# A change to a kernel

A Trainium2 kernel in raw Bass. Each change is traced through the code before it is run; then its result is given, and at the end why.

## The inputs

From the reference program:

~~~python
kernel_name = 'mk_seq_postln_d1_jaxref_r8_17b564'
~~~

The reference program's inputs, by name, type and shape:

~~~text
L0_attn_x: float32 [16, 512, 128]
L0_attn_Wz: float32 [128, 256]
L0_attn_Win: float32 [128, 648]
L0_attn_Wzg: float32 [256, 512]
L0_attn_Wout: float32 [512, 128]
L0_attn_dt_bias: float32 [8]
L0_attn_A_log: float32 [8]
L0_attn_D_param: float32 [8]
L0_ffn_P_w: float32 [64, 128]
L0_ffn_U1: float32 [12, 64]
L0_ffn_U2: float32 [12, 64]
L0_ffn_U3: float32 [12, 64]
L0_ffn_W1: float32 [12, 512, 128]
L0_ffn_W2: float32 [12, 128, 512]
L0_ffn_b2: float32 [12, 128]
~~~

## The kernel

This version passes the check below. Parts that the changes do not touch are left out, as marked.

~~~python
from contextlib import ExitStack
import numpy as np
import concourse.bass as bass
from concourse import mybir
F32 = mybir.dt.float32
F32R = mybir.dt.float32r
I32 = mybir.dt.int32
U32 = mybir.dt.uint32
ALU = mybir.AluOpType
ACT = mybir.ActivationFunctionType
AX = mybir.AxisListType
P = 128
D = 128
NB, T = 16, 512
NC = T // P
H, HD, NS = 8, 64, 64
NQ = H // 2
DI = H * HD
DZ = 2 * D
NK = DZ // P
E, TOPK = 12, 3
HID = 512
NH = HID // P
NG = E * D // T
EG = E // NG
NR = 3
NX2 = NC // 2
B2ROW, B2LO = E * NC, 3 * P // 4
LN_EPS = 1e-5
LOG_EXP = "natural_log_exp_and_others"
MIX_USES = (
    [("xT", "xT", 1), ("dwT", "dw3T", 1), ("dtB", "dt_raw", 1), ("BC", "BC", 1)]
    + [(f"z{k}", "silu", k + 1) for k in range(NK)]
    + [(f"X{c}", "Xd", c + 1) for c in range(2)] + [("G", "Gm", 1), ("rates", "ends", 1), ("X2", "Xd", 3)]
    + [(f"zg{q}", "zg", q + 1) for q in range(NQ)]
    + [("X3", "Xd", 4), ("st01", "state", 2), ("st2", "state", 3)]
    + [(f"y{q}", "gated", q + 1) for q in range(NQ)]
    + [("out", "v", 1), ("lg", "lg", 1)]
)
MIX_USE = {u[0]: n for n, u in enumerate(MIX_USES)}
MIX_FIRST = (
    MIX_USES[:MIX_USE["X2"] + 1] + [("X3", "Xd", 4), ("st01", "state", 2), ("st2", "state", 3)]
    + MIX_USES[MIX_USE["st2"] + 1:]
)
START_BANK = {(0, f"zg{q}"): q for q in range(4)}
START_BANK.update({(0, f"X{c}"): c for c in range(4)})
START_BANK.update({(0, "z0"): 2, (0, "z1"): 3, (0, "lg"): 3, (0, "dwT"): 6, (1, "X2"): 0, (1, "X3"): 2, (1, "BC"): 0, (1, "dtB"): 1, (1, "z0"): 2, (1, "z1"): 3,
                   (1, "X0"): 0, (1, "X1"): 1, (1, "xT"): 4})
START_FREE = {(0, f"zg{q}"): ("Xd", 0, q + 1) for q in range(4)}
START_FREE.update({(0, "X2"): ("silu", 0, 1), (0, "X3"): ("silu", 0, 2), (0, "lg"): ("silu", 1, 2), (1, "X2"): ("Xd", 1, 1), (1, "X3"): ("silu", 1, 1), (1, "BC"): ("zg", 0, 1),
                   (1, "dtB"): ("zg", 0, 2), (1, "z0"): ("zg", 0, 3), (1, "z1"): ("zg", 0, 4),
                   (1, "X0"): ("BC", 1, 1), (1, "X1"): ("dt_raw", 1, 1)})
NX = 2
class Batch:
    def __init__(self, reg, off):
        self.reg, self.off = reg, off
    def prev(self):
        return Batch(self.reg, self.off - 1)
    def index(self):
        if self.reg is None:
            return self.off
        return self.reg + self.off if self.off else self.reg
class Product:
    def __init__(self, sem, name, n, step=1, start=0, less=0):
        self.sem, self.name, self.n, self.step, self.start, self.less = sem, name, n, step, start, less
        self.done = 0
def layer_program(nc, x, Wz, Win, Wzg, Wout, dt_bias, A_log, D_param, P_w, U1T, U2T, U3T, W1T, W2T, b2, out):
    ctx = ExitStack()
    with ctx:
        def sb(name, shape, dt=F32):
            return ctx.enter_context(nc.sbuf_tensor(name, shape, dt))
        sb("before_lines", [P, 32])
        w1_hi, w1_lo = sb("w1_hi", [P, E, HID], F32R), sb("w1_lo", [P, E, HID], F32R)
        w2_hi, w2_lo = sb("w2_hi", [P, NH, E * D], F32R), sb("w2_lo", [P, NH, E * D], F32R)
        wbc_hi, wbc_lo = sb("wbc_hi", [P, 2 * NS], F32R), sb("wbc_lo", [P, 2 * NS], F32R)
        wz_hi, wz_lo = sb("wz_hi", [P, DZ], F32R), sb("wz_lo", [P, DZ], F32R)
        wx_hi, wx_lo = sb("wx_hi", [P, DI], F32R), sb("wx_lo", [P, DI], F32R)
        wzg_hi, wzg_lo = sb("wzg_hi", [P, NK, DI], F32R), sb("wzg_lo", [P, NK, DI], F32R)
        wout = sb("wout", [P, NQ, D])
        b2_tab = sb("b2_tab", [P, NC, D], F32R)
        ident = sb("ident", [P, P])
        ident_c = ident[:, :].unsqueeze(1).to_broadcast([P, NC, P])
        strict_r = sb("strict_r", [P, P], F32R)
        x_in = sb("x_in", [P, NC, D])
        xT = sb("xT", [P, T])
        xT_hi, xT_lo = sb("xT_hi", [P, T], F32R), sb("xT_lo", [P, T], F32R)
        BT, CT = sb("BT", [P, T]), sb("CT", [P, T])
        B_tok = sb("B_tok", [P, NC, NS])
        Xd = sb("Xd", [P, NC, DI])
        Gm = sb("Gm", [P, NC, P])
        Gh = [sb(f"Gh{n}", [P, NC, P]) for n in range(2)]
        Wt = sb("Wt", [P, 2, 2 * T])
        S, St = sb("S", [P, NC - 1, NQ * HD]), sb("St", [P, NQ * HD])
        pw, ut = S[0:P_w.shape[0], 0, 0:D], S[0:P_w.shape[0], 0, D:2 * D]
        ctd = sb("ctd", [P, 2, T - P])
        dA_t, cum_t = sb("dA_t", [P, P]), sb("cum_t", [P, P])
        seg_b = [sb(f"seg_b{n}", [P, T]) for n in range(2)]
        zg = sb("zg", [P, NQ, T])
        dt_s = sb("dt_s", [P, 6, NC * H])
        silu = Wt[:, 0, :].rearrange("p (k t) -> p k t", k=NK)
        strict = zg[:, 0, 0:P]
        Xde = Wt[:, :, :].rearrange("p a b -> p (a b)")[:, 0:(NC - 1) * DI].rearrange("p (c n) -> p c n", c=NC - 1)
        rows, bias_rows = sb("rows", [P, P]), sb("bias_rows", [P, 2, P], F32R)
        row_b = [sb(f"row_b{n}", [P, T]) for n in range(2)]
        dw_dram = nc.dram_tensor("dw_rows", (E, T), F32, kind="Internal").ap()
        dA_dram = nc.dram_tensor("dA_rows", (H, T), F32, kind="Internal").ap()
        cum_dram = nc.dram_tensor("cum_rows", (H, T), F32, kind="Internal").ap()
        fbuf = sb("fbuf", [P, 4, T])
        x1 = fbuf[:, 0, :].rearrange("p (c d) -> p c d", c=NC)
# ... lines 110 to 131 left out
        total = sb("total", [P, NC * NQ])
        wbdt = sb("wbdt", [P, NS + H])
        one, one_r = sb("one", [P, 1]), sb("one_r", [P, 1], F32R)
        router = sb("router", [P, NR * E])
        iota_i, iota_e = sb("iota_i", [P, E], I32), sb("iota_e", [P, E])
        bias_b, neg_a, d_b = sb("bias_b", [P, H]), sb("neg_a", [P, H]), sb("d_b", [P, H])
        xb = [ctx.enter_context(nc.psum_tensor(f"mix_bank{n}", [P, T], F32)) for n in range(NX)]
        hb = [ctx.enter_context(nc.psum_tensor(f"exp_bank{n}", [P, T], F32)) for n in range(NH)]
        rb = ctx.enter_context(nc.psum_tensor("turn_bank", [P, T], F32))
        unit = ctx.enter_context(nc.psum_tensor("unit_bank", [P, T], F32))
        prods = {}
        def product(name, n, step=1, start=0, less=0):
            prods[name] = Product(ctx.enter_context(nc.semaphore(name)), name, n, step, start, less)
        for name, n in dict(
            ps_xT=1, xT=1, xT_lo=1, ps_dtB=1, dt_raw=1, dt_v=15, dt_s=2, dt_q=1, a_split=1, ps_BC=1, BC=1,
            ps_z=NK, tanh=NK, silu=NK, silu_hi=NK, silu_lo=NK, ps_X=NC, Xd=NC, ps_zg=NQ, zg=NQ,
            ps_dA=1, dA=1, ecum=1, ps_G=1, Gm=1, ps_ends=1, end_sum=1, ends=1, end_dt=1, Xde=NC - 1,
            ps_st=2, state=NC - 1, st_tmp=NC - 2, ctd=NQ, scan=H, G_dt=H, W=H,
            ps_yw=NQ, ps_ys=NQ, gated=NQ, ps_out=1, v=1,
            ln1_v=7, ln1_s=2, x1=1, ps_x1T=1, x1T=1, ps_lg=1, lg=1, rt_v=8, rt_s=1, dw=1, ps_dwT=1, dwT=1, dw3T=1, dw3=2,
            ps_h=E - 1, ps_h_full=NH, gelu=NH,
            gelu_hi=NH, gelu_lo=NH // 2, gelu_lo_v=NH // 2, ps_b2=1, acc=1,
            ps_y=NC * NG, comb=NC * (E + 1), ln2_v=7, ln2_s=2, o=1,
        ).items():
            product(name, n)
        product("G_skip", H, 1, 1)
        product("xw", E, less=2)
        product("xw_hi", E + 1, less=1)
        product("xw_lo", E + 1, less=1)
        for part in ("endA", "endB"):
            product(part + "_v", 7, 1, NB - 1)
            product(part + "_s", 2, 1, NB - 1)
            product(part + "_o", 1, 1, NB - 1)
            product(part + "_stored", 1, 16, NB - 1)
        product("x_in", 1, 16)
        product("stored", 1, 16)
        product("dw_out", 1, 16)
        product("rates_out", 2, 16)
        for n in range(2):
            product(f"row_in{n}", E // 2, 16, less=2 - n)
            product(f"seg_in{n}", H // 2, 16, 1)
            product(f"ctd_in{n}", NQ, 16)
        sems = {n: ctx.enter_context(nc.semaphore("set_" + n)) for n in
# ... lines 175 to 178 left out
        def wait(eng, name, b, k=None):
            p = prods[name]
            v = (b.off - p.start) * p.n * p.step + ((p.n if k is None else k) - p.less) * p.step
            seen = waited.setdefault(id(eng), {})
            if (b.reg is None and v <= 0) or seen.get(name, -10**9) >= v:
                return
            seen[name] = v
            eng.wait_ge(p.sem, v if b.reg is None else b.reg * (p.n * p.step) + v)
            if eng is SP:
                alone(SP)
        def alone(eng):
            eng.nop(nofuse=True)
        def sig(name, ins):
            p = prods[name]
            p.done += 1
            ins.then_inc(p.sem, p.step)
        def link(eng, name, b, ins, count):
            count[0] += 1
            sig(name, ins)
            wait(eng, name, b, count[0])
        def mm3(ps, pairs, start=True, stop=True, before=lambda j: None, onto=False):
            last = None
            n = len(pairs)
            for j, (s_hi, s_lo, m_hi, m_lo) in enumerate(pairs):
                before(j)
                nc.tensor.matmul(ps, s_hi, m_hi, start=start and j == 0, stop=False, skip_group_check=onto)
                nc.tensor.matmul(ps, s_hi, m_lo, start=False, stop=False, skip_group_check=onto)
                last = nc.tensor.matmul(ps, s_lo, m_hi, start=False, stop=stop and j == n - 1, skip_group_check=onto)
            return last
        def mix_number(i, use):
            n = MIX_USE[use] % NX
            return NX - 1 - n if i == 0 and use in ("BC", "dtB") else n
        def mix_bank(b, use):
            if (b.off, use) in START_BANK:
                if (b.off, use) in START_FREE:
                    name, off, k = START_FREE[b.off, use]
                    wait(nc.tensor, name, Batch(None, off), k)
                return bank_of(use, b)
            n, before = mix_number(b.off, use), None
            for i in range(max(b.off - 1, 0), b.off + 1):
                for u in MIX_USES if i else MIX_FIRST:
                    if (i, u[0]) == (b.off, use):
                        break
                    if mix_number(i, u[0]) == n and (i, u[0]) not in START_BANK and not (i < 2 and u[0] == "dwT"):
                        before = u, Batch(None, i)
            if before:
                (name, reader, k), owner = before
                wait(nc.tensor, reader, owner.prev() if name == "dwT" else owner, k)
            return xb[n]
        def last_batch(b):
            return b.reg is None and b.off == NB - 1
        def hidden(b):
            return (2, 3, 0, 1) if last_batch(b) else range(NH)
        def first(b):
            return b.reg is None and b.off == 0
        def bank_of(use, b):
            if (b.off, use) in START_BANK:
                return (hb + [rb] + xb)[START_BANK[b.off, use]]
            return xb[mix_number(b.off, use)]
        tok = lambda c: slice(c * P, (c + 1) * P)
        PE, DVE, AC, PO, SP = nc.tensor, nc.vector, nc.scalar, nc.gpsimd, nc.sync
        NCAST = 7
# ... lines 241 to 243 left out
        def round_rest(n, src, hi, lo):
            DVE.tensor_copy(hi, src).then_inc(sems["chain"], 1)
            DVE.wait_ge(sems["chain"], n)
            DVE.tensor_tensor(lo, src, hi.bitcast(F32), ALU.subtract).then_inc(sems["cast"], 1)
        def setup(eng):
# ... lines 249 to 280 left out
            if eng is DVE:
                DVE.wait_ge(sems["win"], 16)
                DVE.wait_ge(sems["pad"], 1)
                round_rest(1, st_win[:, 0:2 * NS], wbc_hi[:, :], wbc_lo[:, :])
                DVE.tensor_copy(wbdt[:, 0:NS], st_win[:, 0:NS]).then_inc(sems["wbdt"], 1)
                DVE.tensor_copy(wbdt[:, NS:NS + H], st_win[:, 2 * NS:2 * NS + H]).then_inc(sems["wbdt"], 1)
            if eng is PE:
                PE.wait_ge(sems["ident"], 2)
# ... lines 289 to 291 left out
        def setup_z(eng):
            if eng is DVE:
                DVE.wait_ge(sems["wz"], 16)
                round_rest(2, st_wz, wz_hi[:, :], wz_lo[:, :])
                round_rest(3, st_win[:, 2 * NS + H:], wx_hi[:, :], wx_lo[:, :])
            if eng is PE:
                PE.wait_ge(sems["cast"], 1)
                PE.wait_ge(sems["wbdt"], 2)
        def setup_masks(eng):
            if eng is DVE:
                DVE.wait_ge(sems["masks"], 5)
                DVE.wait_ge(sems["ident"], 2)
                DVE.tensor_copy(strict_r[:, :], strict)
                DVE.tensor_copy(one_r[:, :], one[:, :]).then_inc(sems["cast"], 1)
                DVE.tensor_copy(iota_e[:, :], iota_i[:, :]).then_inc(sems["cast"], 1)
                DVE.tensor_copy(unit[:, :].rearrange("p (c t) -> p c t", c=NC), ident_c).then_inc(sems["cast"], 1)
                DVE.wait_ge(sems["decay_par"], 48)
        def setup_zg(eng):
            if eng is AC:
                AC.wait_ge(sems["wzg"], 16)
                AC.activation(wzg_hi[:, :, :], st_wzg, ACT.Copy, scale=0.5).then_inc(sems["wzg_hi"], 1)
            if eng is DVE:
                DVE.wait_ge(sems["wzg_hi"], 1)
                DVE.scalar_tensor_tensor(wzg_lo[:, :, :], st_wzg, 0.5, wzg_hi[:, :, :].bitcast(F32),
                                         ALU.mult, ALU.subtract).then_inc(sems["cast"], 1)
                DVE.wait_ge(sems["cast"], NCAST)
        NW, RING = 2 * E, 4
        N1, NHP, LO_V, LO_E, E3 = 12, 2, (0, 1, 2, 3, 19, 20, 21, 22, 23), (2, 3), 4
        LAST_P = max(k for k in range(NW) if k not in LO_V)
# ... lines 321 to 323 left out
        def w_tile(k):
            if k < E:
                return W1T[:, k, :], w1_hi[:, k, :], w1_lo[:, k, :]
            kc, g = divmod(k - E, NG)
            cols = slice(g * T, (g + 1) * T)
            return W2T[kc * P:(kc + 1) * P, cols], w2_hi[:, kc, cols], w2_lo[:, kc, cols]
        def w_stage(k):
            if k < N1:
                return fbuf[:, k % RING, :], sems[f"ring{k % RING}"], 16 * (k // RING + 1)
            slot = late_slot[k - N1]
            return late_stage[slot], sems[f"late{slot}"], 16 * late_slot[:k - N1 + 1].count(slot)
        def w_before(k):
            if k < N1:
                return k - RING
            same = [j for j in range(N1, k) if late_slot[j - N1] == late_slot[k - N1]]
            return same[-1] if same else -1
        def on_dve(k):
            return k in LO_V
        def rests(k):
            return sum(on_dve(j) == on_dve(k) for j in range(k + 1))
        def load_w(eng, ks):
            for k in ks:
                at, landed, n = w_stage(k)
                if eng is SP:
                    old = w_before(k)
                    if old >= 0:
                        if old >= NHP:
                            SP.wait_ge(sems["w_hi"], old - NHP + 1)
                        SP.wait_ge(sems["w_lo1" if on_dve(old) else "w_lo0"], rests(old))
                        SP.wait_ge(landed, n - 16)
                    SP.dma_start(at, w_tile(k)[0]).then_inc(landed, 16)
        def split_w(eng, ks):
            for k in ks:
# ... lines 357 to 363 left out
                elif eng is AC:
                    AC.wait_ge(landed, n)
                    AC.copy(hi, at).then_inc(sems["w_hi"], 1)
                if eng is (DVE if on_dve(k) else PO):
                    if k >= NHP:
                        eng.wait_ge(sems["w_hi"], k - NHP + 1)
                    eng.tensor_tensor(lo, at, hi.bitcast(F32), ALU.subtract).then_inc(sems["w_lo1" if on_dve(k) else "w_lo0"], 1)
        def load_b2(eng):
            if eng is PO:
                wait(PO, "state", Batch(None, 0))
                PO.memset(St[:, :], 0.0).then_inc(sems["b2_zero"], 1)
            if eng is SP:
                SP.wait_ge(sems["b2_zero"], 1)
                for part in range(3):
                    for c in range(NX2):
                        at = B2ROW + (part * NX2 + c) * E
                        SP.dma_start(St[at:at + E, c * D:(c + 1) * D], b2[:, :]).then_inc(sems["b2_in"], 16)
        def split_b2():
            lo = slice(B2LO, P)
# ... lines 383 to 387 left out
            DVE.wait_ge(sems["b2_cut"], 1)
            DVE.tensor_tensor(St[lo, :], St[lo, :], both(lo)[:, 0].bitcast(F32), ALU.subtract).then_inc(sems["b2_cut"], 1)
            DVE.wait_ge(sems["b2_cut"], 2)
            for n in range(2):
                ins = DVE.tensor_copy(both(lo)[:, n], St[lo, :])
            ins.then_inc(sems["b2_cut"], 1)
        def first_weights_ready(eng, k=N1 - 1):
            if eng in (PE, DVE, AC):
                eng.wait_ge(sems["w_lo0"], rests(k))
                eng.wait_ge(sems["w_lo1"], rests(3))
                eng.wait_ge(sems["w_hi"], k + 1 - NHP)
        def second_weights_ready(eng):
            if eng in (PE, AC, DVE):
                eng.wait_ge(sems["w_lo0"], rests(LAST_P))
                eng.wait_ge(sems["w_lo1"], rests(NW - 1))
        def neg_a_ready(eng):
            if eng is AC:
                AC.wait_ge(sems["decay_par"], 48)
                AC.activation(neg_a[:, :], neg_a[:, :], ACT.Exp).then_inc(sems["alog"], 1)
            if eng is DVE:
                DVE.wait_ge(sems["alog"], 1)
                DVE.tensor_scalar(neg_a[:, :], neg_a[:, :], -1.0, None, ALU.mult).then_inc(sems["neg_a"], 1)
            if eng in (PO, DVE):
                eng.wait_ge(sems["neg_a"], 1)
        def router_product(eng):
            if eng is PE:
                PE.wait_ge(sems["small"], 16 * 4)
                PE.wait_ge(sems["pad"], 5)
                wait(PE, "Xd", Batch(None, 0), 1)
                PE.matmul(hb[0][:, 0:NR * E], pw, ut[:, 0:NR * E], start=True, stop=True).then_inc(sems["ps_r"], 1)
            if eng is DVE:
                DVE.wait_ge(sems["ps_r"], 1)
                DVE.tensor_copy(router[:, :], hb[0][:, 0:NR * E]).then_inc(sems["router"], 1)
        def mix_x(eng, b, early=False, parts=(0, 1)):
            if eng is PE:
                if early:
                    PE.wait_ge(sems["x_first"], 16)
                else:
                    wait(PE, "x_in", b)
                xs = acc if early else x_in
                ps = mix_bank(b, "xT")
                for c in range(NC):
                    last = PE.transpose(ps[:, tok(c)], xs[:, c, :], ident[:, :])
                sig("ps_xT", last)
            if eng is AC:
                wait(AC, "ps_xT", b)
                wait(AC, "ps_X" if early else "ps_yw", b.prev())
                if 0 in parts:
                    AC.copy(xT_hi[:, :], bank_of("xT", b)[:, :])
                if 1 in parts:
                    sig("xT", AC.copy(xT[:, :], bank_of("xT", b)[:, :]))
            if eng is DVE:
                wait(DVE, "xT", b)
                wait(DVE, "ps_X" if early else "ps_yw", b.prev())
                sig("xT_lo", DVE.tensor_tensor(xT_lo[:, :], xT[:, :], xT_hi[:, :].bitcast(F32), ALU.subtract))
        def mix_dt(eng, b):
            if eng is PE:
                wait(PE, "xT", b)
                ps = mix_bank(b, "dtB")
                for c in range(NC):
                    last = PE.matmul(ps[:, c * P:c * P + NS + H], xT[:, tok(c)], wbdt[:, :], start=True, stop=True)
                sig("ps_dtB", last)
            ps = bank_of("dtB", b)[:, :].rearrange("p (c n) -> p c n", c=NC)
            e, u, den, one, m, q = (dt_s[:, n, :] for n in range(6))
            flat = delta[:, :, :].rearrange("p c h -> p (c h)")
            if eng is AC:
                wait(AC, "ps_dtB", b)
                wait(AC, "ps_st", b.prev())
                AC.copy(B_tok[:, :, :], ps[:, :, 0:NS])
                wait(AC, "G_dt", b.prev())
                sig("dt_raw", AC.copy(delta[:, :, :], ps[:, :, NS:NS + H]))
        def mix_step(eng, b, on=PO, table=True, parts=(0, 1)):
# ... lines 460 to 473 left out
                def step(ins):
                    link(on, "dt_v", b, ins, n)
                    alone(on)
# ... lines 477 to 504 left out
        def mix_bc(eng, b):
            if eng is PE:
                wait(PE, "xT_lo", b)
                ps = mix_bank(b, "BC")
                sig("ps_BC", mm3(ps[:, :], [(wbc_hi[:, :], wbc_lo[:, :], xT_hi[:, :], xT_lo[:, :])]))
            if eng is AC:
                wait(AC, "ps_BC", b)
                wait(AC, "ps_G", b.prev())
                wait(AC, "ctd", b.prev())
                AC.copy(BT[0:NS, :], bank_of("BC", b)[0:NS, :])
                AC.copy(CT[0:NS, :], bank_of("BC", b)[NS:2 * NS, :])
                sig("BC", AC.copy(CT[NS:2 * NS, :], bank_of("BC", b)[NS:2 * NS, :]))
        def mix_load_next(eng, b):
            if eng is SP:
                wait(SP, "ps_xT", b)
                wait(SP, "x1", b)
                sig("x_in", SP.dma_start(x_in[:, :, :], x_rows(Batch(b.reg, b.off + 1))))
        def x_rows(b):
            return x[b.index()].rearrange("(c p) d -> p c d", p=P) if b.reg is None else \
                x[bass.ds(b.index(), 1), :, :].rearrange("o (c p) d -> p (o c) d", p=P)
        def out_rows(b):
            return out[b.index()].rearrange("(c p) d -> p c d", p=P) if b.reg is None else \
                out[bass.ds(b.index(), 1), :, :].rearrange("o (c p) d -> p (o c) d", p=P)
        def mix_z(eng, b, ks=range(NK)):
            for k in ks:
# ... lines 530 to 534 left out
                if eng is AC:
                    wait(AC, "ps_z", b, k + 1)
                    wait(AC, "ps_yw", b.prev(), NQ - 1)
                    sig("tanh", AC.activation(silu[:, k, :], bank_of(f"z{k}", b)[:, :], ACT.Tanh, scale=0.5))
                if eng is DVE:
# ... lines 540 to 542 left out
        def mix_silu_split(eng, b, on=PO, ks=range(NK)):
            for k in ks:
                if eng is AC:
                    wait(AC, "silu", b, k + 1)
                    wait(AC, "ps_y", b.prev().prev())
                    sig("silu_hi", AC.copy(sp_hi[:, k, :], silu[:, k, :]))
                if eng is on:
                    wait(on, "silu_hi", b, k + 1)
                    sig("silu_lo", on.tensor_tensor(sp_lo[:, k, :], silu[:, k, :], sp_hi[:, k, :].bitcast(F32),
                                                    ALU.subtract))
        def mix_X(eng, b, cs, on=DVE):
            for c in cs:
                if eng is PE:
                    ps = mix_bank(b, f"X{c}")
                    sig("ps_X", mm3(ps[:, :], [(xT_hi[:, tok(c)], xT_lo[:, tok(c)], wx_hi[:, :], wx_lo[:, :])]))
                if eng is on:
                    wait(on, "ps_X", b, c + 1)
                    wait(on, "ps_yw", b.prev())
                    sig("Xd", (AC.copy if on is AC else DVE.tensor_copy)(Xd[:, c, :], bank_of(f"X{c}", b)[:, :]))
        def mix_zg(eng, b, ns=range(NQ)):
            for q in ns:
                if eng is PE:
                    ps = mix_bank(b, f"zg{q}")
                    w = slice(q * P, (q + 1) * P)
                    sig("ps_zg", mm3(ps[:, :], [(wzg_hi[:, k, w], wzg_lo[:, k, w], sp_hi[:, k, :], sp_lo[:, k, :])
                                                for k in range(NK)], before=lambda k: wait(PE, "silu_lo", b, k + 1)))
                if eng is AC:
                    wait(AC, "ps_zg", b, q + 1)
                    wait(AC, "ps_out", b.prev())
                    sig("zg", AC.copy(zg[:, q, :], bank_of(f"zg{q}", b)[:, :]))
        R1 = slice(0, H * NC)
        def mix_rates(eng, b, start=True):
# ... lines 575 to 597 left out
        def rates_out(b, part):
            if part == 0:
                wait(SP, "dA", b)
                wait(SP, "scan", b.prev())
                sig("rates_out", SP.dma_start(dA_dram.rearrange("h (c t) -> (h c) t", t=P)[:, 1:P], dA_t[R1, 1:P]))
            else:
                wait(SP, "ecum", b)
                wait(SP, "ctd", b.prev())
                sig("rates_out", SP.dma_start(cum_dram.rearrange("h (c t) -> (h c) t", t=P), cum_t[R1, :]))
        def rates_back(b):
            wait(SP, "rates_out", b)
            for h in range(2):
                seg_row(b, h)
        def start_rows(eng, b):
            if eng is SP:
                start_row(b, 0)
                start_row(b, 1)
        def seg_row(b, h):
            if first(b):
                SP.dma_start(first_seg[h], dA_dram[h].partition_broadcast(P)).then_inc(sems[f"seg{h % 4}"], 16)
            else:
                sig(f"seg_in{h % 2}", SP.dma_start(seg_b[h % 2][:, :], dA_dram[h].partition_broadcast(P)))
        def start_row(b, q):
            wait(SP, "ps_ys", b if q >= 2 else b.prev(), q - 1 if q >= 2 else None)
            for j in range(2):
                sig(f"ctd_in{q % 2}", SP.dma_start(ctd[j * NS:(j + 1) * NS, q % 2, :],
                                                   cum_dram[2 * q + j, P:T].partition_broadcast(NS)))
        def mix_scores(eng, b):
            if eng is PE:
                wait(PE, "BC", b)
                ps = mix_bank(b, "G")
                for c in range(NC):
                    last = PE.matmul(ps[:, tok(c)], BT[:, tok(c)], CT[:, tok(c)], start=True, stop=True)
                sig("ps_G", last)
            if eng is AC:
                wait(AC, "ps_G", b)
                wait(AC, "G_dt", b.prev())
                sig("Gm", AC.copy(Gm[:, :, :].rearrange("p c t -> p (c t)"), bank_of("G", b)[:, :]))
        def mix_ends(eng, b):
# ... lines 637 to 642 left out
            if eng is AC:
                wait(AC, "end_sum", b)
                wait(AC, "Xde", b.prev())
                wait(AC, "state", b.prev())
                AC.activation(ends[:, :], a_sums[:, 0, 0:NC - 1, :].rearrange("p c h -> p (c h)"), ACT.Exp)
                for j in range(2):
# ... lines 649 to 652 left out
            if eng is PO:
# ... lines 654 to 658 left out
                for c in range(NC - 1):
                    wait(PO, "Xd", b, c + 1)
                    wait(PO, "silu_lo", b)
                    if b.reg is None and b.off == 1:
# ... lines 663 to 665 left out
                        ends[:, c * H:(c + 1) * H].unsqueeze(2).to_broadcast([P, H, HD]), ALU.mult))
        def mix_states(eng, b):
            N = NQ * HD
            place = (("st01", 0, 1), ("st01", N, 1), ("st2", 0, 2))
            if eng is PE:
                for c, (use, at, _) in enumerate(place):
                    if c != 1:
                        wait(PE, "Xde", b, 2 if c == 0 else 3)
                        ps = mix_bank(b, use)
                    xv = Xde[:, c, :].rearrange("p (q j n) -> p j q n", j=2, n=HD)
                    for j in range(2):
                        last = PE.matmul(ps[j * NS:(j + 1) * NS, at:at + N].rearrange("p (q n) -> p q n", n=HD),
                                         B_tok[:, c, :], xv[:, j], start=True, stop=True)
                    if c > 0:
                        sig("ps_st", last)
            if eng is DVE:
                for c, (use, at, k) in enumerate(place):
                    ps = bank_of(use, b)[:, at:at + N]
                    wait(DVE, "ps_st", b, k)
                    wait(DVE, "ps_ys", b.prev())
                    if c == 0:
                        sig("state", DVE.tensor_copy(S[:, 0, :], ps))
                    else:
                        wait(DVE, "state", b, c)
                        sig("st_tmp", DVE.tensor_tensor(
                            St[:, :].rearrange("p (q n) -> p q n", n=HD), S[:, c - 1, :].rearrange("p (q n) -> p q n", n=HD),
                            total[:, c * NQ:(c + 1) * NQ].unsqueeze(2).to_broadcast([P, NQ, HD]), ALU.mult))
                        wait(DVE, "st_tmp", b, c)
                        sig("state", DVE.tensor_tensor(S[:, c, :], St[:, :], ps, ALU.add))
        def mix_score_step(eng, b, h):
            G = Gh[h % 2]
            if eng is AC:
                wait(AC, "Gm", b)
                if h >= 2:
                    wait(AC, "W", b, h - 1)
                else:
                    wait(AC, "W", b.prev())
                for c in range(NC):
                    last = AC.activation(G[:, c, :], Gm[:, c, :], ACT.Copy, scale=delta[:, c, h:h + 1])
                sig("G_dt", last)
        def mix_score_skip(eng, b, h):
            G = Gh[h % 2]
            if eng is DVE:
                wait(DVE, "G_dt", b, h + 1)
                flat = G[:, :, :].rearrange("p c t -> p (c t)")
                sig("G_skip", DVE.scalar_tensor_tensor(flat, unit[:, :], d_b[:, h:h + 1], flat, ALU.mult, ALU.add))
# ... lines 712 to 714 left out
        def mix_decay(eng, b, h):
            q, j = divmod(h, 2)
            W = Wt[:, q % 2, j * T:(j + 1) * T]
            if eng is DVE:
                if first(b):
                    DVE.wait_ge(sems[f"seg{h % 4}"], 16 * (h // 4 + 1))
                else:
                    wait(DVE, f"seg_in{h % 2}", b, h // 2 + 1)
                wait(DVE, "ps_st", b)
                if q >= 2:
                    wait(DVE, "ps_yw", b, q - 1)
                sig("scan", DVE.tensor_tensor_scan(W, first_seg[h] if first(b) else seg_b[h % 2][:, :], unit[:, :], 0.0, ALU.mult, ALU.add))
            ahead = 4 if first(b) else 2
            if eng is SP and h + ahead < H:
                wait(SP, "scan", b, h + 1)
                if first(b) and h == 3:
                    SP.dma_start(wout[:, :, :], Wout.rearrange("(q p) n -> p q n", p=P)).then_inc(sems["wout"], 16)
                    wait(SP, "scan", b, h + 2)
                seg_row(b, h + ahead)
            if eng is PO:
                wait(PO, "scan", b, h + 1)
                wait(PO, "G_dt" if first(b) else "G_skip", b, h + 1)
                sig("W", PO.tensor_tensor(W, W, Gh[h % 2][:, :, :].rearrange("p c t -> p (c t)"), ALU.mult))
        def mix_from_start(eng, b, q):
            if eng is DVE:
                wait(DVE, f"ctd_in{q % 2}", b, 2 * (q // 2 + 1))
                wait(DVE, "BC", b)
                sig("ctd", DVE.tensor_tensor(ctd[:, q % 2, :], ctd[:, q % 2, :], CT[:, P:T], ALU.mult))
        def skip_tables(eng):
            if eng is PO:
                PO.wait_ge(sems["decay_par"], 48)
                for n in range(2):
                    PO.tensor_tensor(row_b[n][:, :].rearrange("p (h t) -> p h t", h=NC),
                                     ident_c,
                                     d_b[:, n * NC:(n + 1) * NC].unsqueeze(2).to_broadcast([P, NC, P]),
                                     ALU.mult).then_inc(sems["diag"], 1)
        def mix_y_skip(eng, b, q):
            if eng is PE:
                ps = mix_bank(b, f"y{q}")
                PE.wait_ge(sems["diag"], 2)
                wait(PE, "Xd", b)
                for c in range(NC):
                    for j in range(2):
                        h = 2 * q + j
                        PE.matmul(ps[j * HD:(j + 1) * HD, tok(c)], Xd[:, c, h * HD:(h + 1) * HD],
                                  row_b[h // NC][:, tok(h % NC)], start=(c == 0), stop=False)
        def mix_y_within(b, q, opens):
            ps = mix_bank(b, f"y{q}") if opens else bank_of(f"y{q}", b)
            wait(PE, "W", b, 2 * q + 2)
            for c in range(NC):
                for j in range(2):
                    h = 2 * q + j
                    at = j * T + c * P
                    last = PE.matmul(ps[j * HD:(j + 1) * HD, tok(c)], Xd[:, c, h * HD:(h + 1) * HD],
                                     Wt[:, q % 2, at:at + P], start=False, stop=not opens and c == NC - 1)
            sig("ps_yw", last)
        def mix_y_carried(b, q, opens):
            ps = mix_bank(b, f"y{q}") if opens else bank_of(f"y{q}", b)
            wait(PE, "state", b)
            wait(PE, "ctd", b, q + 1)
            alone(PE)
            for c in range(1, NC):
                for j in range(2):
                    n = slice(j * NS, (j + 1) * NS)
                    last = PE.matmul(ps[j * HD:(j + 1) * HD, tok(c)], S[n, c - 1, q * HD:(q + 1) * HD],
                                     ctd[n, q % 2, (c - 1) * P:c * P], start=opens and c == 1, stop=not opens and c == NC - 1)
            sig("ps_ys", last)
        def mix_y_pair(eng, b, q):
            if eng is PE:
                mix_y_carried(b, q, True)
                mix_y_carried(b, q + 1, True)
                mix_y_within(b, q, False)
                mix_y_within(b, q + 1, False)
            mix_y(eng, b, q)
            mix_y(eng, b, q + 1)
        def mix_y(eng, b, q):
            if eng is SP and q + 2 < NQ:
                start_row(b, q + 2)
            if eng is DVE:
                wait(DVE, "ps_yw", b, q + 1)
                wait(DVE, "ps_ys", b, q + 1)
                wait(DVE, "zg", b, q + 1)
                sig("gated", DVE.tensor_tensor(zg[:, q, :], bank_of(f"y{q}", b)[:, :], zg[:, q, :], ALU.mult))
# ... lines 798 to 811 left out
        def norm_stats(eng, b, pre, src, cs=range(NC)):
            veps, lnv, r0 = (nrm[:, k, cs[0]:cs[-1] + 1] for k in range(3))
            if eng is DVE:
                n = [0]
                for c in cs:
                    last = DVE.bn_stats(st6[:, c, :], src[:, c, :])
                link(DVE, pre + "_v", b, last, n)
                alone(DVE)
                for c in cs:
                    last = DVE.bn_aggr(mv[:, c, :], st6[:, c, :])
                link(DVE, pre + "_v", b, last, n)
                sig(pre + "_v", DVE.tensor_scalar(veps, mv[:, cs[0]:cs[-1] + 1, 1], LN_EPS, None, ALU.add))
        def norm_root(eng, b, pre, cs=range(NC)):
            veps, lnv, r0 = (nrm[:, k, cs[0]:cs[-1] + 1] for k in range(3))
            if eng is AC:
                wait(AC, pre + "_v", b, 3)
                sig(pre + "_s", AC.activation(lnv, veps, ACT.Ln))
                wait(AC, pre + "_s", b, 1)
                sig(pre + "_s", AC.activation(r0, lnv, ACT.Exp, scale=-0.5))
        def norm_apply(eng, b, pre, src, dst, done, before_write, cs=range(NC)):
# ... lines 832 to 846 left out
        def route_norm(eng, b):
            route_stats(eng, b)
            route_scale(eng, b)
        def route_stats(eng, b, table=True):
            if eng is DVE:
                wait(DVE, "v", b)
            norm_stats(eng, b, "ln1", x_in)
            if eng is AC and table:
                AC.preload_act_table_set(LOG_EXP)
            norm_root(eng, b, "ln1")
        def route_scale(eng, b):
            norm_apply(eng, b, "ln1", x_in, x1, "x1", lambda: wait(DVE, "acc", b.prev()))
        def route_transpose(eng, b):
            if eng is PE:
                wait(PE, "x1", b)
                wait(PE, "acc", b.prev())
                for c in range(NC):
                    last = PE.transpose(rb[:, tok(c)], x1[:, c, :], ident[:, :])
                sig("ps_x1T", last)
            if eng is AC:
                wait(AC, "ps_x1T", b)
                wait(AC, "ps_lg", b.prev())
                sig("x1T", AC.copy(x1T, rb[:, :]))
        def route_logits(eng, b, on=AC):
# ... lines 871 to 883 left out
        def route_weights(eng, b):
            NGR = NC * NR
# ... lines 886 to 929 left out
        def spread_weight(eng, b, e):
            if eng is PE:
# ... lines 932 to 934 left out
                else:
                    wait(PE, "scan", b)
                for c in range(NC):
                    last = PE.transpose(spread_bank[e][:, tok(c)], dw1_cols[:, e * NC + c:e * NC + c + 1].to_broadcast([P, P]), ident[:, :])
                last.then_inc(sems["spread"], 1)
            if eng is AC:
                AC.wait_ge(sems["spread"], e + 1)
                AC.copy(wide[0], spread_bank[e][:, :]).then_inc(sems["weight0"], 1)
        def weigh_hidden(b, hcs):
            DVE.wait_ge(sems["weight0"], 1)
            wait(DVE, "ps_h", b, 1)
            for hc in hcs:
                DVE.tensor_tensor(hb[hc][:, :], hb[hc][:, :], wide[0], ALU.mult).then_inc(sems["scaled"], 1)
        def weigh_input(b, e):
            DVE.wait_ge(sems["spread"], e + 1)
            wait(DVE, "dwr", b)
            if e == 2:
                DVE.wait_ge(sems["scaled"], NH)
            ins = DVE.tensor_tensor(wide[e % 2], spread_bank[e][:, :], x1T, ALU.mult)
            if e == 1:
                ins.then_inc(sems["xw1"], 1)
            else:
                sig("xw", ins)
        def first_split(eng, b, e):
            at, src = (e + 2) % NH, wide[1] if e else rb[:, :]
            if eng is AC:
                wait(AC, "ps_x1T", b)
                if e:
                    AC.wait_ge(sems["xw1"], 1)
                sig("xw_hi", AC.copy(sp_hi[:, at, :], src))
            if eng is DVE:
                wait(DVE, "xw_hi", b, e + 2)
                sig("xw_lo", DVE.tensor_tensor(sp_lo[:, at, :], src, sp_hi[:, at, :].bitcast(F32), ALU.subtract))
# ... lines 968 to 992 left out
        def expert_weight(b, e):
            sig(f"row_in{e % 2}", SP.dma_start(row_b[e % 2][:, :], dw_dram[e].partition_broadcast(P)))
        def expert_prep(eng, b, e):
            expert_row(eng, b, e)
            expert_split(eng, b, e)
# ... lines 998 to 1010 left out
        def in_halves(b, e):
            if last_batch(b) and e == 0:
                return xT_hi[:, :], xT_lo[:, :]
            return sp_hi[:, (e + 2) % NH, :], sp_lo[:, (e + 2) % NH, :]
        def expert_split(eng, b, e, parts=(0, 1)):
# ... lines 1016 to 1037 left out
        def expert_in(eng, b, e):
            if eng is PE:
                hi, lo = in_halves(b, e)
                wait(PE, "xw_lo", b, e + 2)
                for hc in hidden(b) if e == E - 1 else range(NH):
# ... lines 1043 to 1045 left out
                    if first(b) and e == 0:
                        wait(PE, *(("Xd", Batch(None, 1), 3), ("Xd", Batch(None, 1), 3), ("Xd", Batch(None, 1), 4), ("lg", b))[hc])
                    if first(b) and e == 1:
                        PE.wait_ge(sems["scaled"], hc + 1)
# ... lines 1050 to 1056 left out
        def expert_gelu(eng, b, part=range(NH)):
# ... lines 1058 to 1100 left out
        def expert_out(eng, b, c, gs=range(NG)):
# ... lines 1102 to 1111 left out
                    def gelu_ready(k):
                        if m == 0:
                            wait(PE, ("gelu_lo", "gelu_lo_v")[k % 2], b, k // 2 + 1)
# ... lines 1115 to 1133 left out
        def expert_norm_stats(eng, b):
            if eng is DVE:
                wait(DVE, "comb", b)
            norm_stats(eng, b, "ln2", acc)
        def expert_norm(eng, b):
            norm_apply(eng, b, "ln2", acc, acc, "o", lambda: None)
            store(eng, b)
        def store(eng, b):
            if eng is SP:
                wait(SP, "o", b)
                sig("stored", SP.dma_start(out_rows(b), acc[:, :, :]))
        def store_end(eng, b, pre, cs):
            if eng is SP:
                wait(SP, pre + "_o", b)
                cs = slice(cs[0], cs[-1] + 1)
                sig(pre + "_stored", SP.dma_start(out_rows(b)[:, cs, :], acc[:, cs, :]))
        def experts(eng, b, es, ahead):
            for e in es:
                while ahead[0] <= min(e + (3 if first(b) and e < E3 else 2), E - 1):
                    expert_prep(eng, b, ahead[0])
                    ahead[0] += 1
                expert_in(eng, b, e)
        def body(eng, b, front_next, norm_before=True):
# ... lines 1157 to 1164 left out
            elif eng is PE:
                wait(PE, "dw3T", p)
                wait(PE, "Xd", b, 4)
            if norm_before:
                expert_prep(eng, p, 1)
# ... lines 1170 to 1179 left out
            if not norm_before and eng is AC:
                wait(AC, "xw", p, 3)
                AC.copy(unit[:, :].rearrange("p (c t) -> p c t", c=NC), ident_c).then_inc(sems["unit"], 1)
            if not norm_before:
                split_w(eng, [N1 + 3])
# ... lines 1185 to 1190 left out
                    expert_prep(eng, p, 4)
                split_w(eng, [N1 + 4])
                if eng is SP:
                    wait(SP, "xw", p, 3)
                load_w(eng, [N1 + 5, N1 + 6])
                ahead = [6]
            mix_states(eng, b)
            if norm_before or eng is not AC:
                mix_score_step(eng, b, 0)
            if not norm_before:
                expert_prep(eng, p, 5)
                load_w(eng, [N1 + 7])
            experts(eng, p, [2], ahead)
            mix_score_skip(eng, b, 0)
            mix_decay(eng, b, 0)
            if norm_before or eng is not AC:
                mix_score_step(eng, b, 1)
            e = 3
            late_split = ([], [], [], [], [17], [18], [], [])
            late_load = ([], [], [], [], [20], [21], [], [])
            for q in range(NQ):
                if q < 2:
                    mix_from_start(eng, b, q)
                experts(eng, p, [e], ahead)
                if not norm_before:
                    split_w(eng, late_split[2 * q])
                    load_w(eng, late_load[2 * q])
                mix_score_skip(eng, b, 2 * q + 1)
                mix_decay(eng, b, 2 * q + 1)
                if q >= 2:
                    mix_from_start(eng, b, q)
# ... lines 1222 to 1243 left out
            if not norm_before:
                for n in range(2):
                    if eng is SP:
                        wait(SP, "scan", b, H - 1 + n)
                    load_w(eng, [NW - 2 + n])
                split_w(eng, range(LAST_P + 1, NW))
# ... lines 1250 to 1301 left out
        def keep_busy(bank, n):
            for _ in range(n):
                PE.matmul(bank[:, 0:P], ident[:, :], ident[:, :], start=True, stop=True)
# ... lines 1305 to 1586 left out
        def _(eng):
            program(SP)
        @block.tensor
        def _(eng):
            program(PE)
        @block.vector
        def _(eng):
            program(DVE)
        @block.scalar
        def _(eng):
            program(AC)
        @block.gpsimd
        def _(eng):
            program(PO)
# ... lines 1601 to 1604 left out
def kernel(L0_attn_x, L0_attn_Wz, L0_attn_Win, L0_attn_Wzg, L0_attn_Wout, L0_attn_dt_bias, L0_attn_A_log,
# ... lines 1606 to 1619 left out
    aps = [nc.dram_tensor("in_" + k, v.shape, mybir.dt.from_np(v.dtype), kind="ExternalInput").ap() for k, v in arrays.items()]
    res = nc.dram_tensor("result", (NB, T, D), F32, kind="ExternalOutput").ap()
# ... lines 1622 to 1625 left out
~~~

## The check

Each version is built for the chip and then run in the instruction-level simulator with its race detector on. The run must end, and the outputs must be finite and agree with the reference within bounds. A version can fail by a data race, a semaphore race, a deadlock, NaN or inf, wrong values, a read of memory that it has not written, or a refusal by the build. The simulator fills memory that was never written with NaN and refuses most reads of bytes that still belong to an earlier tile.

## Change 1, to the kernel above

~~~diff
--- before.py
+++ after.py
@@ -33,13 +33,13 @@
     + [(f"z{k}", "silu", k + 1) for k in range(NK)]
     + [(f"X{c}", "Xd", c + 1) for c in range(2)] + [("G", "Gm", 1), ("rates", "ends", 1), ("X2", "Xd", 3)]
     + [(f"zg{q}", "zg", q + 1) for q in range(NQ)]
-    + [("X3", "Xd", 4), ("st01", "state", 2), ("st2", "state", 3)]
+    + [("X3", "Xd", 4), ("st01", "state", 1), ("st2", "state", 2)]
     + [(f"y{q}", "gated", q + 1) for q in range(NQ)]
     + [("out", "v", 1), ("lg", "lg", 1)]
 )
 MIX_USE = {u[0]: n for n, u in enumerate(MIX_USES)}
 MIX_FIRST = (
-    MIX_USES[:MIX_USE["X2"] + 1] + [("X3", "Xd", 4), ("st01", "state", 2), ("st2", "state", 3)]
+    MIX_USES[:MIX_USE["X2"] + 1] + [("X3", "Xd", 4), ("st01", "state", 1), ("st2", "state", 2)]
     + MIX_USES[MIX_USE["st2"] + 1:]
 )
 START_BANK = {(0, f"zg{q}"): q for q in range(4)}
@@ -83,7 +83,9 @@
         strict_r = sb("strict_r", [P, P], F32R)
         x_in = sb("x_in", [P, NC, D])
         xT = sb("xT", [P, T])
+        halves_at = nc.sbuf_base
         xT_hi, xT_lo = sb("xT_hi", [P, T], F32R), sb("xT_lo", [P, T], F32R)
+        S_wide = nc.alloc_sbuf_tensor_at("S_wide", [P, 2, 2, NQ * HD], F32, offset=halves_at)
         BT, CT = sb("BT", [P, T]), sb("CT", [P, T])
         B_tok = sb("B_tok", [P, NC, NS])
         Xd = sb("Xd", [P, NC, DI])
@@ -91,6 +93,8 @@
         Gh = [sb(f"Gh{n}", [P, NC, P]) for n in range(2)]
         Wt = sb("Wt", [P, 2, 2 * T])
         S, St = sb("S", [P, NC - 1, NQ * HD]), sb("St", [P, NQ * HD])
+        S_last = S[:, 1:NC - 1, :]
+        S_pad = [S_wide[:, 0], S_wide[:, 1], S_last]
         pw, ut = S[0:P_w.shape[0], 0, 0:D], S[0:P_w.shape[0], 0, D:2 * D]
         ctd = sb("ctd", [P, 2, T - P])
         dA_t, cum_t = sb("dA_t", [P, P]), sb("cum_t", [P, P])
@@ -146,7 +150,7 @@
             ps_xT=1, xT=1, xT_lo=1, ps_dtB=1, dt_raw=1, dt_v=15, dt_s=2, dt_q=1, a_split=1, ps_BC=1, BC=1,
             ps_z=NK, tanh=NK, silu=NK, silu_hi=NK, silu_lo=NK, ps_X=NC, Xd=NC, ps_zg=NQ, zg=NQ,
             ps_dA=1, dA=1, ecum=1, ps_G=1, Gm=1, ps_ends=1, end_sum=1, ends=1, end_dt=1, Xde=NC - 1,
-            ps_st=2, state=NC - 1, st_tmp=NC - 2, ctd=NQ, scan=H, G_dt=H, W=H,
+            ps_st=2, S_zero=1, state_0=1, state=NC - 2, st_tmp=NC - 2, ctd=NQ, scan=H, G_dt=H, W=H,
             ps_yw=NQ, ps_ys=NQ, gated=NQ, ps_out=1, v=1,
             ln1_v=7, ln1_s=2, x1=1, ps_x1T=1, x1T=1, ps_lg=1, lg=1, rt_v=8, rt_s=1, dw=1, ps_dwT=1, dwT=1, dw3T=1, dw3=2,
             ps_h=E - 1, ps_h_full=NH, gelu=NH,
@@ -432,6 +436,8 @@
             if eng is AC:
                 wait(AC, "ps_xT", b)
                 wait(AC, "ps_X" if early else "ps_yw", b.prev())
+                if not early:
+                    wait(AC, "ps_ys", b.prev())
                 if 0 in parts:
                     AC.copy(xT_hi[:, :], bank_of("xT", b)[:, :])
                 if 1 in parts:
@@ -678,20 +684,58 @@
                                          B_tok[:, c, :], xv[:, j], start=True, stop=True)
                     if c > 0:
                         sig("ps_st", last)
-            if eng is DVE:
+            if eng is PO and not first(b):
+                wait(PO, "ps_X", b)
+                if b.reg is None and b.off == 1:
+                    wait(PO, "ps_ys", b.prev())
+                    PO.memset(S_last, 0.0)
+                sig("S_zero", PO.memset(S_wide[:, :, :, :], 0.0))
+            if eng is AC and not first(b):
+                wait(AC, "ps_st", b, 1)
+                wait(AC, "S_zero", b)
+                wait(AC, "ps_ys", b.prev())
+                for j in range(2):
+                    n = slice(j * NS, (j + 1) * NS)
+                    copied = AC.copy(S_pad[0][n, j, :], bank_of("st01", b)[n, 0:N])
+                sig("state_0", copied)
+            if eng is DVE and first(b):
                 for c, (use, at, k) in enumerate(place):
                     ps = bank_of(use, b)[:, at:at + N]
                     wait(DVE, "ps_st", b, k)
-                    wait(DVE, "ps_ys", b.prev())
                     if c == 0:
-                        sig("state", DVE.tensor_copy(S[:, 0, :], ps))
+                        sig("state_0", DVE.tensor_copy(S[:, 0, :], ps))
+                        wait(DVE, "state_0", b)
                     else:
-                        wait(DVE, "state", b, c)
-                        sig("st_tmp", DVE.tensor_tensor(
-                            St[:, :].rearrange("p (q n) -> p q n", n=HD), S[:, c - 1, :].rearrange("p (q n) -> p q n", n=HD),
-                            total[:, c * NQ:(c + 1) * NQ].unsqueeze(2).to_broadcast([P, NQ, HD]), ALU.mult))
+                        wait(DVE, "state", b, c - 1)
+                        sig("st_tmp", DVE.tensor_tensor(groups(St[:, :]), groups(S[:, c - 1, :]), total_of(c), ALU.mult))
                         wait(DVE, "st_tmp", b, c)
                         sig("state", DVE.tensor_tensor(S[:, c, :], St[:, :], ps, ALU.add))
+        def groups(v):
+            return v.rearrange("p (q n) -> p q n", n=HD)
+        def total_of(c, n=slice(0, P)):
+            return total[n, c * NQ:(c + 1) * NQ].unsqueeze(2).to_broadcast([n.stop - n.start, NQ, HD])
+        def mix_carry(eng, b):
+            N = NQ * HD
+            rows_of = [slice(j * NS, (j + 1) * NS) for j in range(2)]
+            if eng is DVE:
+                wait(DVE, "state_0", b)
+                wait(DVE, "S_zero", b)
+                wait(DVE, "ps_ys", b.prev())
+                ps0, ps1 = bank_of("st01", b)[:, 0:N], bank_of("st01", b)[:, N:2 * N]
+                sig("st_tmp", DVE.tensor_tensor(groups(St[:, :]), groups(ps0), total_of(1), ALU.mult))
+                wait(DVE, "st_tmp", b, 1)
+                for j, n in enumerate(rows_of):
+                    last = DVE.tensor_tensor(S_pad[1][n, j, :], St[n, :], ps1[n, :], ALU.add)
+                sig("state", last)
+                wait(DVE, "state", b, 1)
+                for j, n in enumerate(rows_of):
+                    last = DVE.tensor_tensor(groups(St[n, :]), groups(S_pad[1][n, j, :]), total_of(2, n), ALU.mult)
+                sig("st_tmp", last)
+                wait(DVE, "ps_st", b, 2)
+                wait(DVE, "st_tmp", b, 2)
+                for j, n in enumerate(rows_of):
+                    last = DVE.tensor_tensor(S_pad[2][n, j, :], St[n, :], bank_of("st2", b)[n, 0:N], ALU.add)
+                sig("state", last)
         def mix_score_step(eng, b, h):
             G = Gh[h % 2]
             if eng is AC:
@@ -770,13 +814,17 @@
             sig("ps_yw", last)
         def mix_y_carried(b, q, opens):
             ps = mix_bank(b, f"y{q}") if opens else bank_of(f"y{q}", b)
+            wait(PE, "state_0", b)
             wait(PE, "state", b)
             wait(PE, "ctd", b, q + 1)
             alone(PE)
+            if not first(b):
+                wait(PE, "S_zero", b)
             for c in range(1, NC):
                 for j in range(2):
-                    n = slice(j * NS, (j + 1) * NS)
-                    last = PE.matmul(ps[j * HD:(j + 1) * HD, tok(c)], S[n, c - 1, q * HD:(q + 1) * HD],
+                    n = slice(j * NS, (j + 1) * NS) if first(b) else slice(0, P)
+                    state = (S[n, c - 1] if first(b) else S_pad[c - 1][:, j])[:, q * HD:(q + 1) * HD]
+                    last = PE.matmul(ps[j * HD:(j + 1) * HD, tok(c)], state,
                                      ctd[n, q % 2, (c - 1) * P:c * P], start=opens and c == 1, stop=not opens and c == NC - 1)
             sig("ps_ys", last)
         def mix_y_pair(eng, b, q):
@@ -1203,6 +1251,7 @@
             experts(eng, p, [2], ahead)
             mix_score_skip(eng, b, 0)
             mix_decay(eng, b, 0)
+            mix_carry(eng, b)
             if norm_before or eng is not AC:
                 mix_score_step(eng, b, 1)
             e = 3
~~~

### Trace

1. Hunks in order.
 - `MIX_USES` and `MIX_FIRST`: the readers that free `st01` and `st2` become `("state", 1)` and `("state", 2)`.
 - Buffers: `S_wide` [P,2,2,256] F32 is placed at `halves_at`, over `xT_hi`/`xT_lo`. `S_last` is `S[:, 1:3, :]`, and `S_pad` lists three padded states.
 - Products: `S_zero=1` and `state_0=1` are added, and `state` drops from 3 to 2 per batch.
 - `mix_x`: AC also waits on `ps_ys` of the previous batch when not early.
 - `mix_states`: PO clears the pads, AC copies state 0, and DVE keeps the old chain only for the first batch.
 - `mix_carry` is new and runs on DVE. `groups` and `total_of` are helpers.
 - `mix_y_carried`: new waits on `state_0` and `S_zero`, with K=128 operands after batch 0.
 - `body`: `mix_carry` is called after `mix_decay(eng, b, 0)`.

2. Does freeing `st01` at `state` 1 still cover every reader of the bank? NC is 4, so `state` has 2 increments per batch. In `mix_carry`, DVE waits on `state_0` (AC's read of `st01`), reads `ps0`, then reads `ps1` in the instructions that end in `sig("state", last)`. The first `state` increment therefore follows both DVE reads and AC's read. `st2` is read last, under the second increment. In batch 0, DVE waits on `state_0` and then proceeds with c=1 and c=2, giving two `state` increments. The bank table agrees.

3. Does the overlay fit? `xT_hi` and `xT_lo` are 512 * 4 = 2048 bytes each, 4096 together. `S_wide` is 2*2*256*4 = 4096 bytes per partition. The sizes match, given that `halves_at` is where `xT_hi` starts. The builder's handling of `sbuf_base` is not printed.

4. Are the overlaid bytes still in use when cleared? PO waits on `ps_X` of b, all four. The printed readers of both halves are the `mm3` calls of `mix_bc` and `mix_X`. The Trainium skill's TensorE page says matmuls start and complete in program order, so the fourth `ps_X` increment also covers matmuls issued before it. The PE part of `mix_z` and the body's order are partly left out. For the next batch, AC's write of `xT_hi` follows `ps_ys` of the previous batch, or `ps_X` when early, and DVE's write of `xT_lo` follows `xT`. An early call is safe against batch 0, which reads `S` and not `S_wide`. For the last batch, `in_halves` reuses these halves for expert 0, but the split writing them is left out, so that place stays open.

5. Is the arithmetic sound? For head half j, `S_pad[c-1][:, j]` holds the state on rows 64j to 64j+63 and zero on the other 64 rows. Contracting 128 rows of `ctd[:, q % 2, ...]` then gives the old 64-row sum. `S_pad[0]` and `S_pad[1]` are cleared every batch. `S_last` is cleared once in batch 1, after `ps_ys` of batch 0, and only its diagonal blocks are rewritten by printed lines. The VectorE operations of `mix_carry` each take at most one PSUM tensor (`ps0`, `ps1`, or `st2`), which is legal.

6. Semaphore counts, by the formula
`v = (b.off - p.start) * p.n * p.step + ((p.n if k is None else k) - p.less) * p.step`.
 - `state_0`: n=1, start 0. Batch 0 signals on DVE, giving 1. In batch 1 the wait is 1*1+1 = 2, and AC's copy brings it to 2. These agree.
 - `state`: batch 0 leaves 2. In batch 1, k=1 asks 2+1 = 3 and the full wait asks 4. These agree.
 - `st_tmp`: n=2 with two increments per batch, including batch 0. These agree.
 - `S_zero`: it is declared in the dictionary and reaches `product(name, n)`, so start is 0 and less is 0.

7. Who increments `S_zero` in batch 0? The only increment is `sig("S_zero", PO.memset(S_wide[:, :, :, :], 0.0))`, under `if eng is PO and not first(b)`. `first(b)` is true for `Batch(None, 0)`, so batch 0 contributes nothing. The name is new, so no unchanged left-out line signals it. Other products absent from batch 0 are declared with a start: `product("G_skip", H, 1, 1)` and `seg_in` with start 1. `S_zero` has no such start.

8. Run batch 1. PO clears the pads and `S_zero` goes from 0 to 1. AC then reaches `wait(AC, "S_zero", b)` with off=1: v = (1-0)*1 + (1-0) = 2. The guard in `wait` skips only for v <= 0 or a value already seen, and neither holds, so `eng.wait_ge(p.sem, 2)` is emitted. The semaphore stands at 1.

9. Could batch 2 supply the second increment? PO's clear for batch 2 first waits on all of `ps_X` of batch 2. Those matmuls need `xT_hi` and `xT_lo` of batch 2. AC makes `xT_hi` in `mix_x` behind `ps_yw` and `ps_ys` of batch 1. PE can give `ps_ys` of batch 1 only after `state_0` of batch 1, which is AC's copy behind the blocked wait. PE itself also waits for `S_zero` 2, and so does DVE in `mix_carry`. This is a cycle: AC needs PO's second clear, which needs PE's X products of batch 2, which need AC and PE to finish batch 1. Inside a register loop every batch would likewise ask one more than has been delivered.

10. Does anything fail earlier with certainty? Batch 0 keeps the old state chain. Dropping its `ps_ys` wait on the previous batch changes nothing, since that value was at most 0 and skipped. AC's copy in batch 1 is behind the wait, so no wrong read of the pads precedes the stop. Whether left-out lines of `program` compare `done` counts at build time cannot be seen. The stall follows from printed lines on every schedule.

11. Weighing: the overlay, the bank table and the padded product close where printed, and the last-batch halves stay open but are never reached. The `S_zero` count is short by one from batch 1 on, on AC, DVE and PE alike. The forecast is a deadlock in batch 1, with `S_zero` at 1 and three engines waiting for 2.

Verdict before the run: it deadlocks (chance of passing: 3 in 100).

### Result

The version deadlocked.

~~~text
DeadlockException: Deadlock detected!
simulate(): machine quiescent with 41 timeline(s) still parked — deadlock:
  core 0 I-10362: parked on SemWait { wait: SyncWait { sync_type: semaphore, id: 132, ant_name: Some("state_0"), wait_mode: sem_ge_imm, wait_value: Some(2), wait_reg: None }, receive_overhead_ns: 11 }
  core 0 I-16460: parked on SemWait { wait: SyncWait { sync_type: semaphore, id: 131, ant_name: Some("S_zero"), wait_mode: sem_ge_imm, wait_value: Some(2), wait_reg: None }, receive_overhead_ns: 4 }
  core 0 I-19147: parked on SemWait { wait: SyncWait { sync_type: semaphore, id: 173, ant_name: Some("xw_hi"), wait_mode: sem_ge_imm, wait_value: Some(6), wait_reg: None }, receive_overhead_ns: 35 }
  core 0 I-2095: parked on SemWait { wait: SyncWait { sync_type: semaphore, id: 174, ant_name: Some("xw_lo"), wait_mode: sem_ge_imm, wait_value: Some(6), wait_reg: None }, receive_overhead_ns: 29 }
[cut]
~~~

## Trying a fix

Steps 7 to 9 found this: the message's `S_zero` wait for 2 is batch 1's, and the `state_0` wait for 2 sits behind it. The list is cut. The count must start at batch 1, as `G_skip` does; `state_0`, `state` and `st_tmp` signal in batch 0.

~~~diff
--- before.py
+++ after.py
@@ -151,5 +151,5 @@
             ps_z=NK, tanh=NK, silu=NK, silu_hi=NK, silu_lo=NK, ps_X=NC, Xd=NC, ps_zg=NQ, zg=NQ,
             ps_dA=1, dA=1, ecum=1, ps_G=1, Gm=1, ps_ends=1, end_sum=1, ends=1, end_dt=1, Xde=NC - 1,
-            ps_st=2, S_zero=1, state_0=1, state=NC - 2, st_tmp=NC - 2, ctd=NQ, scan=H, G_dt=H, W=H,
+            ps_st=2, state_0=1, state=NC - 2, st_tmp=NC - 2, ctd=NQ, scan=H, G_dt=H, W=H,
             ps_yw=NQ, ps_ys=NQ, gated=NQ, ps_out=1, v=1,
             ln1_v=7, ln1_s=2, x1=1, ps_x1T=1, x1T=1, ps_lg=1, lg=1, rt_v=8, rt_s=1, dw=1, ps_dwT=1, dwT=1, dw3T=1, dw3=2,
@@ -160,4 +160,5 @@
             product(name, n)
         product("G_skip", H, 1, 1)
+        product("S_zero", 1, 1, 1)
         product("xw", E, less=2)
         product("xw_hi", E + 1, less=1)
~~~

With start 1 the batch 1 wait becomes (1-1)*1 + 1 = 1, which the first clear supplies; register batches shift by the same one. PO's clear needs only `ps_X` and the previous `ps_ys`, so no cycle remains in printed lines. The first real run of the overlay is the risk: a left-out reader or writer of `xT_hi` and `xT_lo`, above all in the last batch, could race. That risk looks moderate. Chance of passing: 77 in 100.

The patched version passed the check.

The run confirms the moved count and, in the simulator, the overlay; the patched version was not run on a chip. The patch cures the fault: all `S_zero` waits stay and each still orders the clear before the instructions that use the pads. It gives up no part of the change, and no printed place shows the same slip. The forecast's "the previous `ps_ys`" holds for batch 1 alone; later clears wait on `ps_X` only.

## Why change 1 failed

The rule comes from the code's `wait` formula: a product first signalled in batch 1 needs start 1, or a `less` of one batch's count, or each wait asks one batch too many. Before the change no `S_zero` existed, and batch 0 signalled `state` like the other batches. A chip would hang as well: the Trainium skill's page on debugging hangs names unsatisfiable semaphore waits as a cause (not run).

The trace in hindsight. The forecast of the trace was right. Steps 7 and 8 decided it, with the cycle of step 9 through `ps_X` of batch 2. Recounted, 4096 bytes of overlay, `state` 3 and 4, `state_0` 2 and `S_zero` 2 hold. Step 11 is false where it ends with three engines waiting for `S_zero` at 2, and step 9 where it has PE and DVE waiting there too: in `mix_carry` and in `mix_y_carried` the wait on `state_0` stands before the one on `S_zero`, so DVE and PE cannot get as far as `S_zero` while AC's copy is held. Only AC can park on `S_zero`. The deadlock forecast does not depend on it. Step 5 is also false where it has `S_pad[0]` and `S_pad[1]` cleared every batch: batch 0 has no clear, as step 7 says. Step 3 rested on the unprinted behaviour of `sbuf_base`, and step 4 on left-out parts of `body`, `mix_z` and `expert_split`; the patched version keeps both the overlay and the last-batch halves, so the check found no fault there in the simulator.

To carry over. When a change adds a counted semaphore whose increment is skipped in the first batch, compute the first emitted wait from the declared start, count and `less`, and compare it with the increments that can come while that wait is still held.
